# A change to a kernel

A Trainium2 kernel in raw Bass. Each change is traced through the code before it is run; then its result is given, and at the end why.

## The inputs

The reference program's inputs, by name, type and shape:

~~~text
x: float32 [2, 1024, 256]
ctx_768: float32 [2, 77, 192]
L0_attn_Wq: float32 [256, 256]
L0_attn_Wk: float32 [256, 256]
L0_attn_Wv: float32 [256, 256]
L0_attn_Wo: float32 [256, 256]
L0_attn_last_k_init: float32 [63, 16, 16]
L0_attn_last_v_init: float32 [63, 16, 16]
L0_xattn_w_q: float32 [256, 1024]
L0_xattn_w_k: float32 [192, 1024]
L0_xattn_w_v: float32 [192, 1024]
L0_xattn_w_out: float32 [1024, 256]
L0_xattn_b_out: float32 [256]
L0_ffn_shared_w1: float32 [256, 1024]
L0_ffn_shared_b1: float32 [1024]
L0_ffn_shared_w2: float32 [1024, 256]
L0_ffn_shared_b2: float32 [256]
L0_ffn_router_w: float32 [256, 8]
L0_ffn_router_b: float32 [8]
L0_ffn_exp_w1: float32 [8, 256, 1024]
L0_ffn_exp_b1: float32 [8, 1024]
L0_ffn_exp_w2: float32 [8, 1024, 256]
L0_ffn_exp_b2: float32 [8, 256]
~~~

## The kernel

This version passes the check below. Parts that the changes do not touch are left out, as marked.

~~~python
import numpy as np
import concourse.bass as bass
from concourse import mybir
from concourse.alu_op_type import AluOpType as ALU
ACT = mybir.ActivationFunctionType
AX = mybir.AxisListType
F32 = mybir.dt.float32
F32R = mybir.dt.float32r
BF16 = mybir.dt.bfloat16
I32 = mybir.dt.int32
U32 = mybir.dt.uint32
P = 128
# ... lines 13 to 15 left out
class Region:
    def __init__(self, nc, start, end):
        self.nc, self.at, self.end = nc, start, end
    def place(self, name, shape, dtype):
        size = int(np.prod(shape[1:])) * (2 if dtype == BF16 else 4)
        t = self.nc.alloc_sbuf_tensor_at(name, shape, dtype, offset=self.at)
        self.at += (size + 63) // 64 * 64
        assert self.at <= self.end, (name, self.at, self.end)
        return t
# ... lines 25 to 33 left out
def decoder_layer(nc, x, ctx, wq, wk, wv, wo, last_k, last_v, xq, xk, xv, xo, xb,
                  sw1, sb1, sw2, sb2, rw, rb, ew1, eb1, ew2, eb2, out):
    B, L, D = x.shape
    TOK = B * L
    NT = TOK // P
# ... lines 39 to 41 left out
    DC = D // P
    CK, CD = ctx.shape[1:]
# ... lines 44 to 46 left out
    HP = XA // P
# ... lines 48 to 50 left out
    E, _, FF = ew1.shape
    KF = FF // P
    BLOCKS = (2 * TOK) // P + E
    HROW = 32
    HG = H * HROW // P
    KW = P + W
    b1_rows = nc.dram_tensor("b1_rows", [3, E + 1, FF], BF16, kind="Internal").ap()
    b2_rows = nc.dram_tensor("b2_rows", [3, E + 2, D], BF16, kind="Internal").ap()
    slot_x = nc.dram_tensor("slot_x", [BLOCKS * P, D], F32, kind="Internal").ap()
    slot_y = nc.dram_tensor("slot_y", [BLOCKS * P, D], F32, kind="Internal").ap()
# ... lines 61 to 63 left out
    top = nc.sbuf_usable_end
    keep = Region(nc, base, base + 24 * 1024)
    X = keep.place("X", [P, NT, D], F32)
# ... lines 67 to 71 left out
    before = keep.place("before", [P, P], F32)
    rw_sb = keep.place("rw_sb", [P, DC, E], F32)
    rb_sb = keep.place("rb_sb", [1, E], F32)
    minus_half = keep.place("minus_half", [P, 1], F32)
    b_out = keep.place("b_out", [P, D], F32)
    zeros = keep.place("zeros", [P, D], F32)
    r1 = keep.at
    R1 = 48 * 1024
# ... lines 80 to 90 stand in the diff
    VWh = reg.place("VWh", [P, B, FC, D], F32R)
    VWl = reg.place("VWl", [P, B, FC, D], F32R)
    reg = Region(nc, r3, top)
# ... lines 94 to 99 left out
    qs = reg.place("qs", [P, H, 64], F32)
    ks = reg.place("ks", [P, H, 64], F32)
    r3b = reg.at
# ... lines 103 to 106 left out
    idle = Region(nc, r1 + 4 * WN, r2)
    qe = [idle.place(f"qe{i}", [P, H // 2, P], F32R) for i in range(2)]
    qo = [idle.place(f"qo{i}", [P, H // 2, P], F32R) for i in range(2)]
    kst = [idle.place(f"kst{i}", [P, H // 2, W + KW], F32R) for i in range(2)]
    V = [reg.place(f"V{i}", [P, H, HROW], F32) for i in range(2)]
    vprev = [reg.place(f"vprev{i}", [P, H, HROW], F32) for i in range(2)]
# ... lines 113 to 120 left out
    reg = Region(nc, r1, r2)
    wqT = reg.place("wqT", [P, HP, D], F32)
    xo_sb = reg.place("xo_sb", [P, HP, D], F32)
    KB = reg.place("KB", [P, B, HP, 2 * CK], F32)
# ... lines 125 to 128 left out
    reg = Region(nc, r3b, top)
    VZ = P + 2 * CK + P
    VB = reg.place("VB", [P, HP, B, VZ], F32)
    reg = Region(nc, r2, r3)
# ... lines 133 to 136 left out
    reg = Region(nc, r2 + 2 * 4 * B * DC * FL + 4 * B * FC * D, r3)
    bias1 = reg.place("bias1", [E + 1, FF], F32)
# ... lines 139 to 145 stand in the diff
    XN3c = reg.place("XN3c", [P, D], F32)
    xn2 = reg.place("xn2", [P, D], F32)
# ... lines 148 to 152 left out
    pth = reg.place("pth", [P, FC, P], F32R)
    ptl = reg.place("ptl", [P, FC, P], F32R)
# ... lines 155 to 170 stand in the diff
    run = [reg.place(f"run{i}", [P, NT, E], F32) for i in range(3)]
    pairs_i = reg.place("pairs_i", [1, 1], I32)
# ... lines 173 to 175 left out
    gate = reg.place("gate", [P, NT, 2], F32)
    destf = reg.place("destf", [P, 2, NT], F32)
    dest = reg.place("dest", [P, 2, NT], I32)
    iota8 = reg.place("iota8", [P, E], F32)
    iotab = reg.place("iotab", [1, BLOCKS], F32)
    counts = [reg.place(f"counts{i}", [P, E], F32) for i in range(4)]
    countsi = [reg.place(f"countsi{i}", [P, E], I32) for i in range(2)]
    owner8 = reg.place("owner8", [1, BLOCKS, E], F32)
    owner = [reg.place(f"owner{i}", [1, BLOCKS], F32) for i in range(2)]
# ... lines 185 to 192 stand in the diff
    rank_ps, total_ps = PQ[0][:, 0, 0:NT * E], PQ[0][:, 1, 0:NT * E]
    run0 = run[2][:, :, :]
    sems = {}
    def sem(name):
        sems[name] = nc.alloc_semaphore(name)
        return sems[name]
# ... lines 199 to 203 left out
    passed = sem("passed")
    def pass_waits(eng):
        eng.sem_inc(passed, 1)
    ld = {n: sem("ld_" + n) for n in ("x", "w4", "ctx", "last", "lastv", "xq", "xk", "xv", "xo", "bias",
# ... lines 208 to 213 stand in the diff
    wo_padded = sem("wo_padded")
    ks_hi, ks_lo, ks_dup = sem("ks_hi"), sem("ks_lo"), sem("ks_dup")
    a_names = ("ln", "xn", "xT", "xh", "xl", "qkv", "hi", "lo", "v", "qT", "qE", "qO", "kT",
               "kA", "kD", "pA", "pD", "S", "max", "exp", "tr", "ev0", "ev1", "pv", "rc", "rd", "rT", "rS", "on", "oh",
               "ol", "op", "x1")
    a = {n: sem("a_" + n) for n in a_names}
    a_vp = [sem("a_vp0"), sem("a_vp1")]
    a_k0 = sem("a_k0")
    c_names = ("ln", "xn", "xT", "xh", "xl", "S", "max", "sub", "exp", "sum", "rd", "nrm", "pT", "ph", "pl", "o",
               "x2", "bo", "ln3", "xn3", "x3c", "x3T", "x3", "lg", "lgc", "wh", "wl")
    c = {n: sem("c_" + n) for n in c_names}
    rt, rt_act, rt_pe, rt_idx, rt_done = (sem(n) for n in ("rt", "rt_act", "rt_pe", "rt_idx", "rt_done"))
    ld_raw, ld_raw_pool, w_split = sem("ld_raw"), sem("ld_raw_pool"), sem("w_split")
    zeroed, scattered, z_made = sem("zeroed"), sem("scattered"), sem("z_made")
    f_names = ("xT", "xh", "xl", "up", "act", "hT", "hh", "hl", "dn", "y")
# ... lines 229 to 235 stand in the diff
    block_ctx = nc.Block()
    block = block_ctx.__enter__()
# ... lines 238 to 242 left out
        return P if n < FC - 1 else FLAST
    @block.sync
# ... lines 245 to 251 stand in the diff
        for t, w, s in ((xk_sb, xk, "xk"), (xv_sb, xv, "xv")):
            sp.dma_start(t[:, 0, :], w[0:P, :]).then_inc(ld[s], 16)
            sp.dma_start(t[0:CD - P, 1, :], w[P:CD, :]).then_inc(ld[s], 16)
        sp.dma_start(xo_sb[:, :, :], xo.rearrange("(c p) n -> p c n", p=P)).then_inc(ld["xo"], 16)
        sp.dma_start(X[:, :, :], xf).then_inc(ld["x"], 16)
        sp.wait_ge(bias_split, 6)
        for r in range(3):
            sp.dma_start(b1_rows[r], bias1p[:, r, :]).then_inc(ld["brow"], 16)
            sp.dma_start(b2_rows[r], bias2p[:, r, :]).then_inc(ld["brow"], 16)
        sp.wait_ge(p_pe, CHUNKS)
        sp.dma_start(raw[:, 0:DC * FF].rearrange("p (c f) -> p c f", c=DC),
                     sw1.rearrange("(c p) f -> p c f", p=P)).then_inc(ld_raw, 16)
        sp.dma_start(raw[:, DC * FF:].rearrange("p (c n) -> p c n", c=KF),
                     sw2.rearrange("(c p) n -> p c n", p=P)).then_inc(ld_raw, 16)
        def prev_values(t, k):
# ... lines 267 to 273 stand in the diff
                src = V[1 - k % 2][W:P, :, :]
            for n in range(2):
                half = vprev[k % 2][n * W:(n + 1) * W, n:H:2, :]
                sp.dma_start(half, src[:, n:H:2, :]).then_inc(a_vp[k % 2], 16)
        with sp.Fori(0, B) as b:
            prev_values(b * TB, 0)
            prev_values(b * TB + 1, 1)
# ... lines 281 to 286 stand in the diff
            sp.dma_start(slot_tiles[bass.ds(t, 1)].rearrange("t p d -> p (t d)"), zeros[:, :]).then_inc(zeroed, 16)
        slot_out = slot_y.rearrange("(t p) d -> t p d", p=P)
        with sp.Fori(2 * NT, BLOCKS) as t:
            sp.dma_start(slot_out[bass.ds(t, 1)].rearrange("t p d -> p (t d)"), zeros[:, :]).then_inc(zeroed, 16)
        def raw_weights(e):
            sp.wait_ge(w_split, 2 * (e + 1))
            sp.dma_start(raw[:, 0:DC * FF].rearrange("p (c f) -> p c f", c=DC),
# ... lines 294 to 305 stand in the diff
        sp.wait_ge(c["x3c"], C + NT)
        with sp.Fori(0, NT // 2) as j:
# ... lines 308 to 313 stand in the diff
        def slots(i, par, on):
            if on[0]:
                sp.wait_ge(f["xT"], C + i - 1)
                sp.dma_start(xf_sb[par][:, :], slot_tiles[bass.ds(i - NT, 1)].rearrange("t p d -> p (t d)")).then_inc(f_x[par], 16)
            if on[2]:
                sp.wait_ge(f["y"], C + i - 1)
                sp.dma_start(slot_out[bass.ds(i - 2 - NT, 1)].rearrange("t p d -> p (t d)"), y_sb[par][:, :]).then_inc(f_st[par], 16)
        sweep(sp, NT, pairs, slots)
        sp.wait_ge(g_done, 16 * NT)
    @block.gpsimd
# ... lines 324 to 337 stand in the diff
            steps += 1
            ins.then_inc(made_steps, 1)
        pool.memset(zeros[:, :], 0.0).then_inc(z_made, 1)
        pool.wait_ge(z_made, 1)
        did(pool.memset(ident[:, :], 0.0))
        did(pool.memset(identb[:, :], 0.0))
        did(pool.memset(ones[:, :], 1.0))
        did(pool.memset(onesb[:, :], 1.0))
# ... lines 346 to 351 stand in the diff
        pool.wait_ge(made_steps, steps)
        for m in (ident, identb):
            did(pool.affine_select(out=m[:, :], in_=m[:, :], compare_op=ALU.not_equal, fill=1.0,
# ... lines 355 to 360 stand in the diff
            did(pool.affine_select(out=own, in_=own, compare_op=ALU.is_ge, fill=MASKED, base=0,
                                   pattern=[[-1, P]], channel_multiplier=1))
        did(pool.affine_select(out=prev, in_=prev, compare_op=ALU.is_ge, fill=MASKED, base=-1,
                               pattern=[[0, 2], [1, W]], channel_multiplier=-1))
        pool.wait_ge(made_steps, steps)
# ... lines 366 to 375 stand in the diff
        pool.wait_ge(ld["lastv"], 32)
        pool.wait_ge(ld["last"], 16)
        pool.sem_inc(made, 1)
        pool.wait_ge(ks_hi, 1)
        pool.tensor_copy(ks[0:W, :, 32:48], ks[0:W, :, 0:16]).then_inc(ks_dup, 1)
        pool.wait_ge(p_pe, CHUNKS)
# ... lines 382 to 407 stand in the diff
        pool.wait_ge(a["x1"], C + NT)
        pool.wait_ge(ld_raw, 32)
        def cross(i, par, on):
# ... lines 411 to 414 left out
            if on[1]:
                t = i - 1
                pool.wait_ge(c["xn"], C + t + 1)
                xt = X[:, bass.ds(t, 1), :].rearrange("p t d -> p (t d)")
                pool.tensor_tensor(xt, xt, b_out[:, :], ALU.add).then_inc(c["bo"], 1)
                part = bass.ds(t * (WN // NT), WN // NT)
                high, low = wts[:, 0, 0, part], wts[:, 0, 1, part]
                pool.tensor_copy(high, raw[:, part]).then_inc(c["wh"], 1)
                pool.wait_ge(c["wh"], C + t + 1)
                pool.tensor_tensor(low, raw[:, part], high.bitcast(F32), ALU.subtract).then_inc(c["wl"], 1)
            if on[1]:
                pool.wait_ge(c["rd"], C + t + 1)
                pr = prob2[1 - par][:, :, :]
                pool.tensor_tensor(pr, pr, den2[:, 1, :].unsqueeze(2).broadcast_to([P, XH, CK]), ALU.mult).then_inc(c["nrm"], 1)
# ... lines 429 to 431 left out
        pool.wait_ge(c["x2"], C + NT)
# ... lines 433 to 436 left out
        pool.iota(iotab[:, :], pattern=[[1, BLOCKS]], base=0, channel_multiplier=0,
                  allow_small_or_imprecise_dtypes=True).then_inc(rt_idx, 1)
        pool.wait_ge(rt_idx, 2)
        split_weights(1)
        pool.wait_ge(zeroed, 16 * (2 * BLOCKS - 2 * NT))
        pool.wait_ge(rt_done, 1)
        for t in range(NT):
# ... lines 444 to 456 stand in the diff
                pool.dma_start(raw[:, 0:DC * FF].rearrange("p (c f) -> p c f", c=DC),
                               ew1[g].rearrange("(c p) f -> p c f", p=P)).then_inc(ld_raw_pool, 16)
                pool.dma_start(raw[:, DC * FF:].rearrange("p (c n) -> p c n", c=KF),
                               ew2[g].rearrange("(c p) n -> p c n", p=P)).then_inc(ld_raw_pool, 16)
        pairs = pool.value_load(ends[0:1, E:E + 1], min_val=NT, max_val=BLOCKS // 2)
        pool.wait_ge(f_st[0], pairs * 16 + C)
# ... lines 463 to 474 stand in the diff
    BANKS = ((PQ[0][:, 0, :], 0, 6), (PQ[0][:, 1, :], 6, 12), (PQ[1][:, 0, :], 12, XH))
# ... lines 476 to 485 left out
    def tile_of(t):
        return X[:, bass.ds(t, 1), :].rearrange("p t d -> p (t d)")
# ... lines 488 to 504 left out
    def twice(keys):
        return keys.unsqueeze(2).broadcast_to([P, keys.shape[1], 2, W])
# ... lines 507 to 509 left out
    def _(pe):
        def begins(n):
            if n >= 4:
# ... lines 513 to 519 stand in the diff
            for n in range(3):
                for r in range(DC):
# ... lines 522 to 531 left out
        pe.wait_ge(ld["ctx"], 16)
# ... lines 533 to 544 left out
        pe.wait_ge(ld["xq"], 16)
# ... lines 546 to 554 left out
        for first, w_sb, s in ((CH_K, xk_sb, "xk"), (CH_V, xv_sb, "xv")):
            pe.wait_ge(ld[s], 32)
            for ch in range(2):
                ps = begins(first + ch)
                for p in range(4):
                    o = ps[:, p // 2, p % 2 * B * CK:(p % 2 + 1) * B * CK]
                    at = (4 * ch + p) * P
# ... lines 562 to 566 left out
        for n in range(8):
            b, ch, half = n // 4, n // 2 % 2, n % 2
            ps = begins(CH_A + n)
            for p in range(4):
                last = pe.matmul(ps[:, p // 2, p % 2 * 2 * CK:(p % 2 + 1) * 2 * CK],
                                 wqT[:, 4 * half + p, ch * P:(ch + 1) * P], KB[:, b, 4 * half + p, :],
                                 start=True, stop=True)
            last.then_inc(p_pe, 1)
        pe.wait_ge(ld["xo"], 16)
        pe.wait_ge(p_act, CH_V + 2)
        pe.wait_ge(p_dve, CH_V + 2)
        for n, (b, c0) in enumerate(VW_CH):
            ps = begins(CH_VW + n)
            for ch in range(c0, min(c0 + 4, FC)):
# ... lines 581 to 583 left out
                for p in over:
                    at = P + ch * P - 2 * CK * p
                    last = pe.matmul(o, VB[:, p, b, at:at + M], xo_sb[:, p, :],
                                     start=p == over[0], stop=p == over[-1])
# ... lines 588 to 594 stand in the diff
                    for s in ("qE", "qO", "kA", "kD"):
                        pe.wait_ge(a[s], C + i)
# ... lines 597 to 605 left out
                pe.matmul(ps[:, KW:2 * KW], qo[1 - par][:, u, :], kst[1 - par][:, u, 0:KW],
# ... lines 607 to 616 left out
            def output(w):
# ... lines 618 to 625 left out
                at = w % 8
# ... lines 627 to 633 left out
            for u in range(8):
# ... lines 635 to 648 left out
                if on[2] and u == 1:
                    pe.wait_ge(a["rd"], C + i - 1)
                    pe.wait_ge(a["x1"], C + i - 2)
# ... lines 652 to 688 left out
        pe.wait_ge(a["x1"], C + NT)
        def cross(i, par, on):
# ... lines 691 to 730 left out
            if on[3]:
# ... lines 732 to 736 left out
                for ch in range(DC):
                    last = pe.matmul(cross_l, x3t[:, ch, :], rw_sb[:, ch, :], start=False, stop=ch == 1)
                last.then_inc(c["lg"], 1)
            if on[2]:
                batch = bass.ds((i - 2) // TB, 1)
                pe.wait_ge(c["x2"], C + i - 2)
                for k, (c0, c1) in enumerate(TCH):
# ... lines 744 to 749 left out
        pe.wait_ge(ld["small"], 48)
# ... lines 751 to 754 left out
        def experts(routed):
            def body(i, par, on):
                def weights_of(block, rows):
                    if not routed:
                        return (lambda part, lo, n: wts[:, 0, part, lo:lo + n]), (lambda n, at: rows[0:3, at:at + n])
# ... lines 760 to 766 stand in the diff
                            lambda n, at: rows[0:3, bass.ds(stage * width + at, n)])
                if on[1]:
                    weight, bias = weights_of(i - 1, b1r)
# ... lines 770 to 773 left out
                    for n in range(2):
                        pe.matmul(ps[:, n, :], onesb[0:3, :], bias(512, n * 512), start=True, stop=False)
                    for ch in range(DC):
                        for part in range(2):
                            for n in range(2):
                                pe.matmul(ps[:, n, :], fxh[:, ch, :], weight(part, ch * FF + n * 512, 512), start=False, stop=False)
                        for n in range(2):
                            last = pe.matmul(ps[:, n, :], fxl[:, ch, :], weight(0, ch * FF + n * 512, 512), start=False, stop=ch == 1)
# ... lines 782 to 788 left out
                if on[2]:
                    weight, bias = weights_of(i - 2, b2r)
                    pe.wait_ge(f["hl"], C + (i - 1) * 2)
                    pe.wait_ge(f["y"], C + i - 2)
                    pe.matmul(down_y, onesb[0:3, :], bias(D, 0), start=True, stop=False)
                    for k in range(KF):
                        last = split_product(pe, down_y, (hth[:, k, :], htl[:, k, :]),
                                             [weight(part, DC * FF + k * D, D) for part in range(2)], False, k == KF - 1)
                    last.then_inc(f["dn"], 1)
# ... lines 798 to 805 left out
        pe.wait_ge(ld["b1r"], 32)
# ... lines 807 to 809 left out
        pairs = pe.value_load(ends[0:1, E:E + 1], min_val=NT, max_val=BLOCKS // 2)
        sweep(pe, NT, pairs, experts(True))
    @block.scalar
# ... lines 813 to 819 stand in the diff
            copy(WTh[:, ch, :], PQ[CH_WT + ch][:, :, :].rearrange("p a n -> p (a n)")[:, 0:3 * D]).then_inc(p_act, 1)
# ... lines 821 to 825 left out
        copy(kinit[:, 0:4, :], PQ[CH_KI % 4][:, 0, 0:4 * W].rearrange("p (a w) -> p a w", a=4)).then_inc(p_act, 1)
# ... lines 827 to 832 stand in the diff
                for q in range(2):
                    for r in range(2):
# ... lines 835 to 837 left out
                        if first == CH_K:
                            last = copy(KB[half, :, p, r * CK:(r + 1) * CK], src, XD ** -0.5)
                        else:
                            last = copy(VB[half, p, :, P + r * CK:P + (r + 1) * CK], src)
# ... lines 842 to 847 left out
        for n, (b, c0) in enumerate(VW_CH):
# ... lines 849 to 852 left out
            else:
                copy(VWh[:, b, c0, :], ps[:, 0, 0:D])
# ... lines 855 to 861 stand in the diff
                n, is_on, _ = unit(i, par, on, w)
                if is_on and w % 2:
# ... lines 864 to 877 left out
                if on[0] and u == 3:
# ... lines 879 to 881 left out
                    for m, at, scale in ((qs[:, :, 0:32], 0, DH ** -0.5), (ks[:, :, :], D, 1.0)):
# ... lines 883 to 886 left out
                    copy(V[par][:, :, 0:DH], self_qkv[:, 1, 0:D].rearrange("p (h d) -> p h d", h=H)).then_inc(a["v"], 1)
# ... lines 888 to 908 left out
        act.wait_ge(a["x1"], C + NT)
        def cross(i, par, on):
# ... lines 911 to 925 left out
            if on[1]:
# ... lines 927 to 930 left out
                for h in range(h0, h1):
                    last = nc.scalar.activation(prob2[1 - par][:, h, :], ps[:, h * CK:(h + 1) * CK], ACT.Exp,
                                                bias=negm2[:, h:h + 1], accum_out=den2[:, 0, h:h + 1])
# ... lines 934 to 940 left out
        def experts(routed):
            def body(i, par, on):
# ... lines 943 to 949 left out
                if on[2] and routed:
                    act.wait_ge(f["dn"], C + i - 1)
                    act.wait_ge(f_st[par], (i - par - 2 - NT) * 8 + C)
                    copy(y_sb[par][:, :], down_y).then_inc(f["y"], 1)
                if on[1]:
                    for n in range(2):
                        act.wait_ge(f["hT"], C + (i - 1) * 2 + n + 1)
                        copy(hth[:, 4 * n:4 * n + 4, :], down_t[:, n, :].rearrange("p (a n) -> p a n", a=4)).then_inc(f["hh"], 1)
# ... lines 958 to 960 left out
        pairs = act.value_load(ends[0:1, E:E + 1], min_val=NT, max_val=BLOCKS // 2)
        sweep(act, NT, pairs, experts(True))
        for t in range(NT):
            act.wait_ge(g_add, 2 * (t + 1))
            act.dma_start(of[:, t, :], X[:, t, :]).then_inc(g_done, 16)
    @block.vector
    def _(dve):
        def less_high(o, whole, high):
            return dve.tensor_tensor(o, whole, high.bitcast(F32), ALU.subtract)
        steps = 0
        def step(ins):
            nonlocal steps
# ... lines 973 to 980 stand in the diff
        dve.wait_ge(ld["bias"], 80)
        for whole, parts in ((bias1, bias1p), (bias2, bias2p)):
# ... lines 983 to 999 left out
        dve.tensor_copy(kinit[:, 4:8, :], PQ[CH_KI % 4][:, 1, 0:4 * W].rearrange("p (a w) -> p a w", a=4)).then_inc(p_dve, 1)
# ... lines 1001 to 1006 stand in the diff
                for q in range(2):
                    for r in range(2):
# ... lines 1009 to 1011 left out
                        if first == CH_K:
                            last = dve.tensor_scalar(KB[half, :, p, r * CK:(r + 1) * CK], src, XD ** -0.5, None, ALU.mult)
                        else:
                            last = dve.tensor_copy(VB[half, p, :, P + r * CK:P + (r + 1) * CK], src)
# ... lines 1016 to 1022 left out
        dve.wait_ge(ld["brow"], 96)
        for n, (b, c0) in enumerate(VW_CH):
# ... lines 1025 to 1033 left out
        def layer_norm_steps(o, tile, st, s, free):
# ... lines 1035 to 1037 left out
            def variance(t):
# ... lines 1039 to 1042 left out
                dve.tensor_scalar(st[:, 7:8], st[:, 7:8], EPS, None, ALU.add).then_inc(s, 1)
            def normalized(t):
                dve.wait_ge(s, C + t * 4 + 4)
                dve.wait_ge(free, C + t)
# ... lines 1047 to 1053 stand in the diff
                w = u - 2
                n, is_on, _ = unit(i, par, on, w)
# ... lines 1056 to 1059 left out
                if on[2] and u == 0:
# ... lines 1061 to 1064 left out
                    dve.tensor_copy(rden[:, :, :], den[:, par, :].unsqueeze(2).broadcast_to([P, H, HROW])).then_inc(a["rd"], 1)
# ... lines 1066 to 1068 left out
                if on[2] and u == 3:
                    dve.wait_ge(a["pv"], C + (i - 1) * 8)
                    dve.wait_ge(a["rS"], C + i - 1)
                    dve.tensor_tensor(o_sb[:, :, :], self_o, o_sb[:, :, :], ALU.mult).then_inc(a["on"], 1)
# ... lines 1073 to 1075 left out
                if on[0] and u == 3:
# ... lines 1077 to 1079 left out
                    less_high(ks[:, :, 16:32], self_qkv[:, 0, D:2 * D].rearrange("p (h d) -> p h d", h=H), ks[:, :, 0:16]).then_inc(a["lo"], 1)
# ... lines 1081 to 1086 left out
                if on[0] and u == 5:
                    dve.wait_ge(a["qT"], C + i + 1)
                    dve.tensor_copy(qo[par][64:P, :, :].rearrange("p (a c) n -> p a (c n)", a=2), self_qkv[64:P, :, :]).then_inc(a["qO"], 1)
                if on[1]:
                    n, _, _ = unit(i, par, on, u)
                    dve.wait_ge(a["S"], n + 1)
                    dve.tensor_reduce(negm[:, 1 - par, 2 * u:2 * u + 2], self_s[:, u % 2, 0:2 * KW].rearrange("p (n k) -> p n k", n=2),
                                      AX.X, ALU.max, negate=True).then_inc(a["max"], 1)
                if on[2] and u == 6:
                    dve.wait_ge(a["op"], C + i - 1)
                    xt = tile_of(i - 2)
                    dve.tensor_tensor(xt, self_m[:, 0:D], xt, ALU.add).then_inc(a["x1"], 1)
# ... lines 1099 to 1110 left out
        dve.wait_ge(a["x1"], C + NT)
        dve.wait_ge(ld["small"], 48)
        def cross(i, par, on):
            if on[3]:
# ... lines 1115 to 1118 left out
                dve.tensor_tensor(xt, cross_o, xt, ALU.add).then_inc(c["x2"], 1)
                dve.wait_ge(c["x2"], C + t + 1)
# ... lines 1121 to 1129 left out
            if on[3]:
                dve.wait_ge(c["xn3"], C + t + 1)
                dve.tensor_copy(XN3[:, bass.ds(t, 1), :].rearrange("p t d -> p (t d)"), XN3c[:, :]).then_inc(c["x3c"], 1)
            if on[1]:
                dve.wait_ge(c["exp"], C + (i - 1) * 2)
                for k, (ps, h0, h1) in enumerate(BANKS):
                    dve.wait_ge(c["S"], C + (i - 1) * 3 + k + 1)
                    dve.tensor_reduce(negm2[:, h0:h1], ps[:, 0:(h1 - h0) * CK].rearrange("p (h k) -> p h k", k=CK),
                                      AX.X, ALU.max, negate=True).then_inc(c["max"], 1)
                dve.wait_ge(c["max"], C + i * 3)
                dve.wait_ge(c["pT"], C + (i - 2) * 3)
                for ps, h0, h1 in BANKS[1:]:
                    dve.tensor_tensor(prob2[1 - par][:, h0:h1, :], ps[:, 0:(h1 - h0) * CK].rearrange("p (h k) -> p h k", k=CK),
                                      negm2[:, h0:h1].unsqueeze(2).broadcast_to([P, h1 - h0, CK]), ALU.add).then_inc(c["sub"], 1)
# ... lines 1144 to 1155 left out
            if on[1]:
# ... lines 1157 to 1159 left out
                dve.tensor_reduce(den2[:, 0, h1:XH], prob2[1 - par][:, h1:XH, :], AX.X, ALU.add).then_inc(c["sum"], 1)
                dve.wait_ge(c["sum"], C + i)
                dve.reciprocal(den2[:, 1, :], den2[:, 0, :]).then_inc(c["rd"], 1)
            if on[3]:
                dve.wait_ge(c["lg"], C + i - 2)
                dve.tensor_copy(logits[:, bass.ds(i - 3, 1), :].rearrange("p t e -> p (t e)"), cross_l).then_inc(c["lgc"], 1)
# ... lines 1166 to 1169 left out
        def route(ins):
            nonlocal done
            done += 1
            ins.then_inc(rt, 1)
            dve.wait_ge(rt, done)
# ... lines 1175 to 1215 left out
        route(dve.tensor_scalar(countsi[1][:, :], countsi[0][:, :], P.bit_length() - 1, None, ALU.arith_shift_right))
        route(dve.tensor_copy(counts[3][:, :], countsi[1][:, :]))
        route(dve.tensor_copy(counts[0][:, :], counts[3][:, :]))
        at, span = 0, 1
        while span < E:
            dve.tensor_copy(counts[1 - at][:, 0:span], counts[at][:, 0:span])
            route(dve.tensor_tensor(counts[1 - at][:, span:E], counts[at][:, span:E], counts[at][:, 0:E - span], ALU.add))
            at, span = 1 - at, span * 2
        end, first = counts[at][:, :], counts[2][:, :]
        route(dve.tensor_tensor(first, end, counts[3][:, :], ALU.subtract))
        route(dve.tensor_scalar(first, first, float(P), None, ALU.mult))
        route(dve.tensor_tensor(dest8, run[src][:, :, :], run0, ALU.subtract))
        route(dve.tensor_tensor(dest8, rank_ps.rearrange("p (t e) -> p t e", e=E), dest8, ALU.add))
        route(dve.tensor_tensor(dest8, dest8, first.unsqueeze(1).broadcast_to([P, NT, E]), ALU.add))
        for k, hot in enumerate((hot0, hot1)):
            route(dve.tensor_tensor(hot, hot, dest8, ALU.mult))
            route(dve.tensor_reduce(destf[:, k, :], hot, AX.X, ALU.add))
        route(dve.tensor_copy(dest[:, :, :], destf[:, :, :]))
        route(dve.tensor_tensor(owner8[:, :, :], iotab[:, :].unsqueeze(2).broadcast_to([1, BLOCKS, E]),
                                end[0:1, :].unsqueeze(1).broadcast_to([1, BLOCKS, E]), ALU.is_ge))
# ... lines 1236 to 1242 stand in the diff
        route(dve.tensor_scalar(pairs_i[:, :], ends[0:1, E:E + 1], 1, None, ALU.arith_shift_right))
        dve.tensor_copy(ends[0:1, E:E + 1], pairs_i[:, :]).then_inc(rt_done, 1)
        def experts(routed):
            def body(i, par, on):
# ... lines 1247 to 1249 left out
                if on[2] and not routed:
                    dve.wait_ge(f["dn"], C + i - 1)
                    xt = tile_of(i - 2)
                    dve.tensor_tensor(xt, down_y, xt, ALU.add).then_inc(f["y"], 1)
                if on[1]:
                    for n in range(2):
                        dve.wait_ge(f["hh"], C + (i - 1) * 2 + n + 1)
                        less_high(htl[:, 4 * n:4 * n + 4, :], down_t[:, n, :].rearrange("p (a n) -> p a n", a=4),
                                  hth[:, 4 * n:4 * n + 4, :]).then_inc(f["hl"], 1)
            return body
        sweep(dve, 0, NT // 2, experts(False))
        dve.wait_ge(rt_done, 1)
# ... lines 1262 to 1271 stand in the diff
        'L0_xattn_b_out', 'L0_ffn_shared_w1', 'L0_ffn_shared_b1', 'L0_ffn_shared_w2', 'L0_ffn_shared_b2',
        'L0_ffn_router_w', 'L0_ffn_router_b', 'L0_ffn_exp_w1', 'L0_ffn_exp_b1', 'L0_ffn_exp_w2',
        'L0_ffn_exp_b2']
_OUTS = [((2, 1024, 256), 'float32')]
def kernel(**inputs):
# ... lines 1277 to 1286 left out
    for i, (shape, dtype) in enumerate(_OUTS):
# ... lines 1288 to 1292 left out
~~~

## The check

Each version is built for the chip and then run in the instruction-level simulator with its race detector on. The run must end, and the outputs must be finite and agree with the reference within bounds. A version can fail by a data race, a semaphore race, a deadlock, NaN or inf, wrong values, a read of memory that it has not written, or a refusal by the build. The simulator fills memory that was never written with NaN and refuses most reads of bytes that still belong to an earlier tile. The race detector takes semaphore waits and drains, with what follows from them, as order. Queue order serves between TensorE's matmuls and transposes, except in the row-tile case below; on another engine it does not order a compute instruction's write after an earlier compute instruction's read, whatever the distance. It also counts as data races, when nothing orders them, two engines on one PSUM bank and 32-partition quadrant, reads included; two matmuls from different row tiles of one tiling mode into one bank and quadrant; and two Pool instructions in which different Q7 cores both read or both write the same 16 partitions, the cores being counted from each operand's start partition. A wait on an engine's compute instruction covers its earlier compute instructions. Most reads of SBUF or PSUM bytes last written under another tensor's name are refused, padding included.

## Change 1, to the kernel above

~~~diff
--- before.py
+++ after.py
@@ -80,11 +80,13 @@
     r2 = r1 + R1
     R2 = 157 * 512
     r3 = r2 + R2
+    PLACES = 3
     WN = 2 * KF * D
     reg = Region(nc, r1, r3)
     raw = reg.place("raw", [P, WN], F32)
-    wts = reg.place("wts", [P, 2, 2, WN], F32R)
-    after_wts = reg.at
+    wts = reg.place("wts", [P, PLACES, 2, WN], F32R)
+    hth = reg.place("hth", [P, KF, P], F32R)
+    htl = reg.place("htl", [P, KF, P], F32R)
     reg = Region(nc, r2, r3)
     Ah = reg.place("Ah", [P, B, DC, FL], F32R)
     Al = reg.place("Al", [P, B, DC, FL], F32R)
@@ -139,7 +141,8 @@
     bias1p = reg.place("bias1p", [E + 1, 3, FF], BF16)
     bias2 = reg.place("bias2", [E + 2, D], F32)
     bias2p = reg.place("bias2p", [E + 2, 3, D], BF16)
-    reg = Region(nc, r3, top)
+    top2 = (top - 2 * (E + 1) * FF) // 64 * 64
+    reg = Region(nc, r3, top2)
     XN3 = reg.place("XN3", [P, NT, D], F32)
     r3c = reg.at
     logits = reg.place("logits", [P, NT, E], F32)
@@ -155,16 +158,13 @@
     x3t = reg.place("x3t", [P, DC, P], F32)
     stats2 = reg.place("stats2", [P, 16], F32)
     stats3 = reg.place("stats3", [P, 16], F32)
-    reg = Region(nc, after_wts, r3)
-    b1r = reg.place("b1r", [3, (E + 1) * FF], BF16)
-    reg = Region(nc, r3c + NT * E * 4, top)
+    b1r = Region(nc, top2, top).place("b1r", [3, (E + 1) * FF], BF16)
+    reg = Region(nc, r3c + NT * E * 4, top2)
     b2r = reg.place("b2r", [3, (E + 2) * D], BF16)
     xf_sb = [reg.place(f"xf{i}", [P, D], F32) for i in range(2)]
     fxh = reg.place("fxh", [P, DC, P], F32R)
     fxl = reg.place("fxl", [P, DC, P], F32R)
     hact = reg.place("hact", [P, FF], F32)
-    hth = reg.place("hth", [P, KF, P], F32R)
-    htl = reg.place("htl", [P, KF, P], F32R)
     y_sb = [reg.place(f"y{i}", [P, D], F32) for i in range(2)]
     e8 = [reg.place(f"e8_{i}", [P, NT, E], F32) for i in range(6)]
     s16 = [reg.place(f"s16_{i}", [P, NT], F32) for i in range(4)]
@@ -185,8 +185,8 @@
     stage_of = reg.place("stage_of", [1, BLOCKS], I32)
     place_of = reg.place("place_of", [1, BLOCKS], I32)
     ends = reg.place("ends", [1, E + 1], I32)
-    ya = [reg.place(f"ya{i}", [P, D], F32) for i in range(2)]
-    yb = [reg.place(f"yb{i}", [P, D], F32) for i in range(2)]
+    ya = Region(nc, r3, r3c).place("ya", [P, NT, D], F32)
+    yb = Region(nc, r1, r1 + 4 * WN).place("yb", [P, NT, D], F32)
     PQ = [nc.alloc_psum_tensor(f"PQ{i}", [P, 2, 512], F32) for i in range(4)]
     RT_SHIFTED, RT_SEL = 2, 10
     sel = e8[4][:, :, :]
@@ -208,6 +208,8 @@
                                       "small", "brow", "b1r")}
     made = sem("made")
     made_steps = sem("made_steps")
+    v_made = sem("v_made")
+    kv_made = sem("kv_made")
     p_pe, p_act, p_dve = sem("p_pe"), sem("p_act"), sem("p_dve")
     p_steps = sem("p_steps")
     bias_split = sem("bias_split")
@@ -229,7 +231,7 @@
     f = {n: sem("f_" + n) for n in f_names}
     f_x = [sem("f_x0"), sem("f_x1")]
     f_st = [sem("f_st0"), sem("f_st1")]
-    g_y = [sem("g_y0"), sem("g_y1")]
+    g_y = [sem(f"g_y{t}") for t in range(NT)]
     g_add, g_done, g_mid = sem("g_add"), sem("g_done"), sem("g_mid")
     credited = [*a.values(), *c.values(), *f.values(), *a_vp, *f_st]
     C = CREDIT
@@ -245,7 +247,7 @@
     def _(sp):
         for n, w in enumerate((wq, wk, wv, wo)):
             sp.dma_start(w4[:, n, :, :], w.rearrange("(c p) i -> p c i", p=P)).then_inc(ld["w4"], 16)
-        sp.wait_ge(made_steps, 9)
+        sp.wait_ge(made_steps, 10)
         sp.dma_start(lastk[1:W, :, :], last_k).then_inc(ld["last"], 16)
         sp.dma_start(ctx_sb[:, :, :], ctx.rearrange("b k d -> k b d")).then_inc(ld["ctx"], 16)
         sp.dma_start(xq_sb[:, :, :], xq.rearrange("(c p) n -> p c n", p=P)).then_inc(ld["xq"], 16)
@@ -267,7 +269,8 @@
             sp.wait_ge(a["pv"], C + 8 * t - 8)
             pass_waits(sp)
             if k == 0:
-                sp.wait_ge(made, 9)
+                sp.wait_ge(made, 3)
+                sp.wait_ge(v_made, 6)
                 src = vinit[W:P, :, :]
             else:
                 sp.wait_ge(a["v"], C + t)
@@ -281,6 +284,9 @@
             with sp.Fori(1, TB // 2) as j:
                 prev_values(b * TB + j * 2, 2)
                 prev_values(b * TB + j * 2 + 1, 3)
+        sp.wait_ge(a["x1"], C + NT)
+        sp.wait_ge(ld["brow"], 16 * 6)
+        sp.dma_start(b1r[:, :], b1_rows.rearrange("r e f -> r (e f)")).then_inc(ld["b1r"], 16)
         sp.wait_ge(z_made, 1)
         slot_tiles = slot_x.rearrange("(t p) d -> t p d", p=P)
         with sp.Fori(0, BLOCKS) as t:
@@ -294,12 +300,9 @@
                          ew1[e].rearrange("(c p) f -> p c f", p=P)).then_inc(ld_raw, 16)
             sp.dma_start(raw[:, DC * FF:].rearrange("p (c n) -> p c n", c=KF),
                          ew2[e].rearrange("(c p) n -> p c n", p=P)).then_inc(ld_raw, 16)
-        sp.wait_ge(c["x2"], C + NT)
-        sp.wait_ge(ld["brow"], 16 * 6)
-        sp.dma_start(b1r[:, :], b1_rows.rearrange("r e f -> r (e f)")).then_inc(ld["b1r"], 16)
+        raw_weights(0)
         sp.wait_ge(c["lgc"], C + NT)
         sp.dma_start(b2r[:, :], b2_rows.rearrange("r e f -> r (e f)")).then_inc(ld["b1r"], 16)
-        raw_weights(0)
         def load_shared(i, par):
             sp.wait_ge(f["xT"], C + i - 1)
             sp.dma_start(xf_sb[par][:, :], XN3[:, bass.ds(i, 1), :].rearrange("p t d -> p (t d)")).then_inc(f_x[par], 16)
@@ -308,6 +311,7 @@
             load_shared(j * 2, 0)
             load_shared(j * 2 + 1, 1)
         raw_weights(1)
+        raw_weights(2)
         sp.wait_ge(scattered, 16 * 2 * NT)
         sp.wait_ge(rt_done, 1)
         pairs = sp.value_load(ends[0:1, E:E + 1], min_val=NT, max_val=BLOCKS // 2)
@@ -324,14 +328,6 @@
     def _(pool):
         for s in credited:
             pool.sem_inc(s, C)
-        pool.dma_start(bias1[0:1, :], sb1.rearrange("(o n) -> o n", o=1)).then_inc(ld["bias"], 16)
-        pool.dma_start(bias1[1:E + 1, :], eb1).then_inc(ld["bias"], 16)
-        pool.dma_start(bias2[0:1, :], sb2.rearrange("(o n) -> o n", o=1)).then_inc(ld["bias"], 16)
-        pool.dma_start(bias2[1:E + 1, :], eb2).then_inc(ld["bias"], 16)
-        pool.dma_start(bias2[E + 1:E + 2, :], xb.rearrange("(o n) -> o n", o=1)).then_inc(ld["bias"], 16)
-        pool.dma_start(rw_sb[:, :, :], rw.rearrange("(c p) e -> p c e", p=P)).then_inc(ld["small"], 16)
-        pool.dma_start(rb_sb[:, :], rb.rearrange("(o n) -> o n", o=1)).then_inc(ld["small"], 16)
-        pool.dma_start(b_out[:, :], xb.rearrange("(o n) -> o n", o=1).broadcast_to([P, D])).then_inc(ld["small"], 16)
         steps = 0
         def did(ins):
             nonlocal steps
@@ -346,6 +342,8 @@
         did(pool.memset(before[:, :], 1.0))
         did(pool.memset(minus_half[:, :], -0.5))
         did(pool.memset(window[:, :], 0.0))
+        did(pool.memset(qs[:, :, :], 0.0))
+        did(pool.memset(ks[:, :, :], 0.0))
         did(pool.memset(lastk[:, :, :], 0.0))
         did(pool.memset(vinit[:, :, :], 0.0))
         did(pool.memset(wo_pad[:, :, :, :], 0.0))
@@ -355,6 +353,14 @@
                                    base=0, pattern=[[-1, P]], channel_multiplier=1))
         did(pool.affine_select(out=before[:, :], in_=before[:, :], compare_op=ALU.is_gt, fill=0.0,
                                base=0, pattern=[[1, P]], channel_multiplier=-1))
+        pool.dma_start(bias1[0:1, :], sb1.rearrange("(o n) -> o n", o=1)).then_inc(ld["bias"], 16)
+        pool.dma_start(bias1[1:E + 1, :], eb1).then_inc(ld["bias"], 16)
+        pool.dma_start(bias2[0:1, :], sb2.rearrange("(o n) -> o n", o=1)).then_inc(ld["bias"], 16)
+        pool.dma_start(bias2[1:E + 1, :], eb2).then_inc(ld["bias"], 16)
+        pool.dma_start(bias2[E + 1:E + 2, :], xb.rearrange("(o n) -> o n", o=1)).then_inc(ld["bias"], 16)
+        pool.dma_start(rw_sb[:, :, :], rw.rearrange("(c p) e -> p c e", p=P)).then_inc(ld["small"], 16)
+        pool.dma_start(rb_sb[:, :], rb.rearrange("(o n) -> o n", o=1)).then_inc(ld["small"], 16)
+        pool.dma_start(b_out[:, :], xb.rearrange("(o n) -> o n", o=1).broadcast_to([P, D])).then_inc(ld["small"], 16)
         owns = window[:, 0:P], window[:, P + 2 * W:]
         prev = window[:, P:P + 2 * W].rearrange("p (n w) -> p n w", n=2)
         for own in owns:
@@ -366,10 +372,6 @@
         for own in owns:
             did(pool.affine_select(out=own, in_=own, compare_op=ALU.is_ge, fill=MASKED, base=W - 1,
                                    pattern=[[1, P]], channel_multiplier=-1))
-        did(pool.memset(qs[:, :, :], 0.0))
-        did(pool.memset(ks[:, :, :], 0.0))
-        did(pool.memset(KB[:, :, :, :], 0.0))
-        did(pool.memset(VB[:, :, :, :], 0.0))
         pool.wait_ge(made_steps, steps)
         pool.dma_start(vinit[1:W, :, 0:DH], last_v).then_inc(ld["lastv"], 16)
         pool.dma_start(vinit[W + 1:P, :, 0:DH], last_v).then_inc(ld["lastv"], 16)
@@ -382,26 +384,18 @@
         pool.wait_ge(p_act, CHUNKS)
         pool.wait_ge(ks_dup, 1)
         for i in range(2):
-            pool.memset(V[i][:, :, :], 0.0).then_inc(made, 1)
-        for i in range(2):
-            pool.wait_ge(made, 3 + 2 * i)
             pool.memset(qe[i][64:P, :, :].bitcast(F32), 0.0).then_inc(made, 1)
-            pool.wait_ge(made, 4 + 2 * i)
-            pool.memset(qo[i][0:64, :, :].bitcast(F32), 0.0).then_inc(made, 1)
-        pool.wait_ge(made, 7)
-        for i in range(2):
-            pool.memset(vprev[i][:, :, :], 0.0).then_inc(made, 1)
         def inverse_deviation(st, s, t):
             pool.wait_ge(s, C + t * 4 + 3)
             pool.tensor_tensor(st[:, 8:9], st[:, 7:8], minus_half[:, :], ALU.pow).then_inc(s, 1)
         with pool.Fori(0, NT) as t:
             inverse_deviation(stats, a["ln"], t)
         def split_weights(g):
-            if g <= 2:
+            if g <= PLACES:
                 pool.wait_ge(ld_raw, 32 * (g + 1))
             else:
-                pool.wait_ge(ld_raw_pool, 32 * (g - 2))
-            high, low = wts[:, g % 2, 0, :], wts[:, g % 2, 1, :]
+                pool.wait_ge(ld_raw_pool, 32 * (g - PLACES))
+            high, low = wts[:, g % PLACES, 0, :], wts[:, g % PLACES, 1, :]
             pool.tensor_copy(high, raw[:, :]).then_inc(w_split, 1)
             pool.wait_ge(w_split, 2 * g + 1)
             pool.tensor_tensor(low, raw[:, :], high.bitcast(F32), ALU.subtract).then_inc(w_split, 1)
@@ -444,13 +438,14 @@
             for k in range(2):
                 pool.indirect_dma_start(slot_x, bass.IndirectOffsetOnAxis(dest[:, k, t:t + 1], 0),
                                         XN3[:, t, :], None).then_inc(scattered, 16)
-        for g in range(2, E + 1):
-            if g == 2:
-                pool.wait_ge(f["dn"], C + NT)
-            else:
-                e = pool.value_load(ends[0:1, g - 3:g - 2], min_val=0, max_val=BLOCKS)
+        split_weights(2)
+        for g in range(PLACES, E + 1):
+            if g > PLACES:
+                e = pool.value_load(ends[0:1, g - PLACES - 1:g - PLACES], min_val=0, max_val=BLOCKS)
                 pool.wait_ge(f["dn"], e + (C + NT))
                 pass_waits(pool)
+            else:
+                pool.wait_ge(f["dn"], C + NT)
             split_weights(g)
             if g < E:
                 pool.wait_ge(w_split, 2 * (g + 1))
@@ -463,12 +458,9 @@
         pool.wait_ge(f_st[1], pairs * 16 + C)
         pass_waits(pool)
         for t in range(NT):
-            if t >= 2:
-                pool.wait_ge(g_add, 2 * (t - 1))
-            pool.indirect_dma_start(ya[t % 2][:, :], None, slot_y,
-                                    bass.IndirectOffsetOnAxis(dest[:, 0, t:t + 1], 0)).then_inc(g_y[t % 2], 16)
-            pool.indirect_dma_start(yb[t % 2][:, :], None, slot_y,
-                                    bass.IndirectOffsetOnAxis(dest[:, 1, t:t + 1], 0)).then_inc(g_y[t % 2], 16)
+            for k, y in enumerate((ya, yb)):
+                pool.indirect_dma_start(y[:, t, :], None, slot_y,
+                                        bass.IndirectOffsetOnAxis(dest[:, k, t:t + 1], 0)).then_inc(g_y[t], 16)
     self_qkv, self_s, self_t = PQ[0], PQ[1], PQ[2]
     self_o = PQ[3][:, 0, :].rearrange("p (g n) -> p g n", g=HG)
     self_m = PQ[3][:, 1, :]
@@ -513,7 +505,7 @@
                 pe.wait_ge(p_act, n - 3)
                 pe.wait_ge(p_dve, n - 3)
             return PQ[n % 4]
-        pe.wait_ge(made, 1)
+        pe.wait_ge(made_steps, 15)
         pe.wait_ge(ld["w4"], 64)
         for ch in range(DC):
             ps = begins(CH_WT + ch)
@@ -588,7 +580,8 @@
             last.then_inc(p_pe, 1)
         pe.wait_ge(p_act, CHUNKS)
         pe.wait_ge(p_dve, CHUNKS)
-        pe.wait_ge(made, 9)
+        pe.wait_ge(made, 3)
+        pe.wait_ge(v_made, 6)
         def self_attention(i, par, on, starts=0):
             def scores(u):
                 if u == 0:
@@ -760,7 +753,7 @@
                     width = FF if rows is b1r else D
                     at_block = bass.ds(block - NT, 1)
                     stage = pe.value_load(stage_of[0:1, at_block], min_val=1, max_val=E)
-                    place = pe.value_load(place_of[0:1, at_block], min_val=0, max_val=1)
+                    place = pe.value_load(place_of[0:1, at_block], min_val=0, max_val=PLACES - 1)
                     if rows is b1r:
                         pe.wait_ge(w_split, stage * 2 + 2)
                     return (lambda part, lo, n: wts[:, bass.ds(place, 1), part, lo:lo + n].rearrange("p o n -> p (o n)"),
@@ -813,7 +806,8 @@
     def _(act):
         def copy(o, i, scale=1.0):
             return nc.scalar.activation(o, i, ACT.Copy, scale=scale)
-        act.wait_ge(made, 1)
+        act.wait_ge(made_steps, 15)
+        act.wait_ge(ld["last"], 16)
         copy(ks[0:W, :, 0:16].bitcast(F32R), lastk[:, :, :]).then_inc(ks_hi, 1)
         for ch in range(DC):
             act.wait_ge(p_pe, CH_WT + ch + 1)
@@ -827,6 +821,7 @@
         for ch in range(2):
             act.wait_ge(p_pe, CH_WQ + ch + 1)
             copy(wqT[:, 4 * ch:4 * ch + 2, :], PQ[(CH_WQ + ch) % 4][:, 0, :].rearrange("p (a d) -> p a d", a=2)).then_inc(p_act, 1)
+        act.wait_ge(kv_made, 2)
         for first in (CH_K, CH_V):
             for ch in range(2):
                 act.wait_ge(p_pe, first + ch + 1)
@@ -855,7 +850,8 @@
                 last = copy(VWh[0:FLAST, b, c0 + 1, :], ps[0:FLAST, 0, D:2 * D])
             last.then_inc(p_act, 1)
         act.wait_ge(p_pe, CHUNKS)
-        act.wait_ge(made, 9)
+        act.wait_ge(made, 3)
+        act.wait_ge(v_made, 6)
         def self_attention(i, par, on, starts=0):
             for u in range(8):
                 w = u - 2
@@ -973,8 +969,10 @@
             steps += 1
             ins.then_inc(p_steps, 1)
             dve.wait_ge(p_steps, steps)
+        dve.memset(KB[:, :, :, :], 0.0).then_inc(kv_made, 1)
+        dve.memset(VB[:, :, :, :], 0.0).then_inc(kv_made, 1)
         dve.wait_ge(ld["w4"], 64)
-        dve.wait_ge(made_steps, 10)
+        dve.wait_ge(made_steps, 12)
         dve.tensor_copy(wo_pad[:, :, :, 0:DH], w4[:, 3, :, :].rearrange("p c (h d) -> p c h d", h=H)).then_inc(wo_padded, 1)
         dve.wait_ge(ks_hi, 1)
         less_high(ks[0:W, :, 16:32], lastk[:, :, :], ks[0:W, :, 0:16]).then_inc(ks_lo, 1)
@@ -1001,6 +999,7 @@
         for ch in range(2):
             dve.wait_ge(p_pe, CH_WQ + ch + 1)
             dve.tensor_copy(wqT[:, 4 * ch + 2:4 * ch + 4, :], PQ[(CH_WQ + ch) % 4][:, 1, :].rearrange("p (a d) -> p a d", a=2)).then_inc(p_dve, 1)
+        dve.wait_ge(kv_made, 2)
         for first in (CH_K, CH_V):
             for ch in range(2):
                 dve.wait_ge(p_pe, first + ch + 1)
@@ -1047,7 +1046,12 @@
                 return dve.tensor_scalar(o, tile(t), st[:, 6:7], st[:, 8:9], ALU.subtract, ALU.mult)
             return moments, variance, normalized
         dve.wait_ge(p_pe, CHUNKS)
-        dve.wait_ge(made, 9)
+        for i in range(2):
+            dve.memset(V[i][:, :, :], 0.0).then_inc(v_made, 1)
+            dve.memset(vprev[i][:, :, :], 0.0).then_inc(v_made, 1)
+            dve.memset(qo[i][0:64, :, :].bitcast(F32), 0.0).then_inc(v_made, 1)
+        dve.wait_ge(made, 3)
+        dve.wait_ge(v_made, 6)
         dve.wait_ge(ld["x"], 16)
         def self_attention(i, par, on, starts=0):
             for u in range(8):
@@ -1236,7 +1240,13 @@
         route(dve.tensor_reduce(owner[0][:, :], owner8[:, :, :], AX.X, ALU.add))
         route(dve.tensor_scalar(owner[0][:, :], owner[0][:, :], float(E - 1), 1.0, ALU.min, ALU.add))
         route(dve.tensor_copy(stage_of[:, :], owner[0][:, :]))
-        route(dve.tensor_scalar(place_of[:, :], stage_of[:, :], 1, None, ALU.bitwise_and))
+        assert PLACES == 3 and all(g * 11 // 32 == g // 3 for g in range(E + 1))
+        route(dve.tensor_scalar(owner[1][:, :], owner[0][:, :], 11.0, None, ALU.mult))
+        route(dve.tensor_copy(place_of[:, :], owner[1][:, :]))
+        route(dve.tensor_scalar(place_of[:, :], place_of[:, :], 5, None, ALU.arith_shift_right))
+        route(dve.tensor_copy(owner[1][:, :], place_of[:, :]))
+        route(dve.scalar_tensor_tensor(owner[1][:, :], owner[1][:, :], -3.0, owner[0][:, :], ALU.mult, ALU.add))
+        route(dve.tensor_copy(place_of[:, :], owner[1][:, :]))
         route(dve.tensor_copy(ends[0:1, 0:E], end[0:1, :]))
         route(dve.tensor_scalar(owner[1][0:1, 0:1], end[0:1, E - 1:E], 1.0, None, ALU.add))
         route(dve.tensor_copy(ends[0:1, E:E + 1], owner[1][0:1, 0:1]))
@@ -1262,10 +1272,10 @@
         pairs = dve.value_load(ends[0:1, E:E + 1], min_val=NT, max_val=BLOCKS // 2)
         sweep(dve, NT, pairs, experts(True))
         for t in range(NT):
-            dve.wait_ge(g_y[t % 2], 32 * (t // 2 + 1))
-            dve.scalar_tensor_tensor(X[:, t, :], ya[t % 2][:, :], gate[:, t, 0:1], X[:, t, :], ALU.mult, ALU.add).then_inc(g_add, 1)
+            dve.wait_ge(g_y[t], 32)
+            dve.scalar_tensor_tensor(X[:, t, :], ya[:, t, :], gate[:, t, 0:1], X[:, t, :], ALU.mult, ALU.add).then_inc(g_add, 1)
             dve.wait_ge(g_add, 2 * t + 1)
-            dve.scalar_tensor_tensor(X[:, t, :], yb[t % 2][:, :], gate[:, t, 1:2], X[:, t, :], ALU.mult, ALU.add).then_inc(g_add, 1)
+            dve.scalar_tensor_tensor(X[:, t, :], yb[:, t, :], gate[:, t, 1:2], X[:, t, :], ALU.mult, ALU.add).then_inc(g_add, 1)
     block_ctx.__exit__(None, None, None)
 _INS = ['x', 'ctx_768', 'L0_attn_Wq', 'L0_attn_Wk', 'L0_attn_Wv', 'L0_attn_Wo', 'L0_attn_last_k_init',
         'L0_attn_last_v_init', 'L0_xattn_w_q', 'L0_xattn_w_k', 'L0_xattn_w_v', 'L0_xattn_w_out',
~~~

### Trace

1. The diff in order.
 - `wts` gets 3 places; `hth`/`htl` follow it in r1..r3; `b1r` goes to top2..top, with later regions capped at `top2`.
 - `ya`/`yb` become [P, NT, D] over r3..r3c and over `raw`.
 - New `v_made` and `kv_made`; one `g_y` per tile.
 - SP: `made_steps` 10; `made` 3 plus `v_made` 6; `b1r` loaded after `x1`; `raw_weights(0)` earlier; `raw_weights(2)` added.
 - Pool: bias DMAs later, `qs`/`ks` memsets earlier, KB/VB/V/vprev/qo memsets gone, `split_weights` modulo 3, unthrottled gathers.
 - PE, ACT, DVE: new waits; DVE gains the memsets, the modulo-3 `place_of` and the new combine reads.

2. Sizes. KF=8 and D=256 give WN=4096. E=8, NT=16, XH=16. CK=77 fits R2: Ah+Al is 39424 and VWh+VWl is 40960, total 80384. The r1..r3 region holds 49152+80384=129536 bytes. `raw` 16384, `wts` 98304, `hth`+`htl` 8192 make 122880, which fits.

3. Does the r3..top2 area still fit? `r1` is `keep.at`, not base+24K. With the unseen keep lines taken as two fp32 and two bf16 squares plus `window`, keep is about 21440 bytes, so r3 is about 150976 above base. The Trainium skill's SBUF page gives roughly 208 KiB usable, 212992. Less `b1r` at 18432, about 43600 remain.
 - Cross phase: XN3 16384, logits 512, XN3c+xn2 2048, pth+ptl 10240, x3t 1024, stats 128. The omitted lines plausibly hold two 1024-byte splits, prob2 9856 and 192 of small tiles. Sum 42432.
 - Expert phase: 16896 + b2r 5120 + xf 2048 + fx 2048 + hact 4096 + y 2048 + e8 3072 + s16 256 + run 1536 + about 4350 of small tiles, near 41470.
 Both fit, the first with under 2 KiB to spare. Base and the hidden placements are unseen, so some risk stays.

4. `made_steps` order: ident 1, identb 2, ones 3, onesb 4, before 5, minus_half 6, window 7, qs 8, ks 9, lastk 10, vinit 11, wo_pad 12, the ident selects 13 and 14, before 15. SP waits 10 before the load into `lastk`, DVE 12 before `wo_pad`, PE 15 before using identities. ACT waits 15 and `ld["last"]` 16, so both its `ks` target and its `lastk` source are ready. All constants match.

5. `made`: one `sem_inc`, then two `qe` memsets, total 3. Waiters use 3, and this covers the window masks and the `lastv` load. `v_made`: two trips of V, vprev, qo, total 6. SP, PE, ACT and DVE all wait 6. The two adjacent Pool memsets both start at partition 64, so the same Q7 cores serve the same partitions. The next full-width Pool operation waits `a["ln"]`, which DVE raises only after `made` 3. No core conflict.

6. Can the DVE memsets of V, vprev and qo hit live bytes, as the wait right before them is only `p_pe` CHUNKS? V and vprev lie over VB, qo over the tail of KB and over `xk_sb`. PE is the last reader of all of these, and PE had waited on `p_act` and `p_dve` at CH_V+2. ACT's last copies write VWh in r2..r3, which is disjoint. Closed by PE's completed chunks.

7. KB and VB memsets now start DVE's stream. Both DVE and ACT wait `kv_made` 2 before the first K copy, so the same-engine write after write is ordered too. PE learns of the zero padding through `p_dve`. A tile under VB that is live this early would already have been harmed by Pool's old memset; KB's neighbours in its region are separate placements.

8. `b1r` at the top replaces self-attention bytes. SP waits `a["x1"]` C+16, the last result of that phase, and `brow` 96. Cross buffers stop at `top2`. `b2r` still waits `lgc`. PE still needs `ld["b1r"]` 32, the sum of both loads.

9. Weight pipeline. `ld_raw` is 32 for shared, 64, 96, 128 after `raw_weights(0..2)`. `split_weights(1)` waits 64, (2) waits 96, (3) waits 128; g=4 waits `ld_raw_pool` 32. SP's reloads wait `w_split` 2, 4, 6. SP reaches `raw_weights(2)` before its `scattered` wait, while Pool has issued the scatters before `split_weights(2)`, so there is no cycle.
 Reuse: g=3 takes place 0 after all 16 shared downs. g=4 takes place 1 after ends[0], the end of stage 1. g=8 takes place 2 after ends[4], the end of stage 5. Each is the stage that last held the place.

10. Places 1 and 2 and `hth`/`htl` cover Ah..VWl. Pool has waited `x2` C+16 before writing them. ACT writes `hth` after `hT`, behind all PE cross work; DVE writes `htl` after `hh`. PE's earlier reads are complete by then.

11. `place_of`: owner 1..8 times 11, shifted by 5, gives 0,0,1,1,1,2,2,2. Owner minus three times that gives 1,2,0,1,2,0,1,2. The values are small exact integers, every operation goes through `route`, and PE's bound is PLACES-1=2. `owner[1]` is rewritten before its next use.

12. `ya` overwrites XN3. The shared loads and the scatters finished before routed stores began, and Pool waits both `f_st` semaphores first.
 `yb` overwrites `raw`. Does the final `low` subtraction of g=8 still read `raw`? Pool itself does not wait `w_split` 18. A routed block of stage 8 makes PE wait `stage * 2 + 2` = 18, and its result passes through `y` and the store to `f_st`. This needs a stage-8 block, which an expert with tokens, or a padding block, supplies. Ordinary inputs give one.

13. Each `g_y[t]` receives exactly two DMAs and is waited at 32, the full count the DMA page of the Trainium skill requires. The 32 gathers have separate destinations, so dropping the `g_add` throttle exposes no buffer. DVE reads ya and yb under the names the gathers wrote. Fourteen more semaphores leave the total well under 256.

14. No failure follows from the printed lines. The riskiest new access is the `yb` gather over `raw`, closed by `pe.wait_ge(w_split, stage * 2 + 2)` through `f_st`; next is the tight space below `top2`. The forecast is a pass.

Verdict before the run: it passes the check (chance of passing: 80 in 100).

### Result

The version passed the check.

## Why change 1 passed

A near version failed with a semaphore race:

~~~text
SemaphoreRace: DVE (I-8488) waits for semaphore $215 g_y0 >= 32, which can be met by Pool (I-947) (incremented it to 16), Pool (I-950) (incremented it to 32) and also by Pool (I-983) (incremented it to 112), Pool (I-986) (incremented it to 128): on hardware the wait may pass after either.
~~~

From that version to this one:

~~~diff
--- before.py
+++ after.py
@@ -232,5 +232,5 @@
     f_x = [sem("f_x0"), sem("f_x1")]
     f_st = [sem("f_st0"), sem("f_st1")]
-    g_y = [sem("g_y0"), sem("g_y1")]
+    g_y = [sem(f"g_y{t}") for t in range(NT)]
     g_add, g_done, g_mid = sem("g_add"), sem("g_done"), sem("g_mid")
     credited = [*a.values(), *c.values(), *f.values(), *a_vp, *f_st]
@@ -461,5 +461,5 @@
             for k, y in enumerate((ya, yb)):
                 pool.indirect_dma_start(y[:, t, :], None, slot_y,
-                                        bass.IndirectOffsetOnAxis(dest[:, k, t:t + 1], 0)).then_inc(g_y[t % 2], 16)
+                                        bass.IndirectOffsetOnAxis(dest[:, k, t:t + 1], 0)).then_inc(g_y[t], 16)
     self_qkv, self_s, self_t = PQ[0], PQ[1], PQ[2]
     self_o = PQ[3][:, 0, :].rearrange("p (g n) -> p g n", g=HG)
@@ -1273,5 +1273,5 @@
         sweep(dve, NT, pairs, experts(True))
         for t in range(NT):
-            dve.wait_ge(g_y[t % 2], 32 * (t // 2 + 1))
+            dve.wait_ge(g_y[t], 32)
             dve.scalar_tensor_tensor(X[:, t, :], ya[:, t, :], gate[:, t, 0:1], X[:, t, :], ALU.mult, ALU.add).then_inc(g_add, 1)
             dve.wait_ge(g_add, 2 * t + 1)
~~~

The easiest place to break was the final combine. The throttle `pool.wait_ge(g_add, 2 * (t - 1))` is gone, so Pool can issue all 32 gathers without waiting for DVE.

In the near version, even tiles shared `g_y0`. Tiles 0, 2, 4 and 6 raise it to 32, 64, 96 and 128. The message says that DVE's wait for 32 can be met by I-947 and I-950, and also by I-983 and I-986, whose counts 112 and 128 are those of tile 6. A wait meant for tile 0 could then pass on a later tile's completions. The kernel before the change also shared two semaphores, but its throttle held tile 2's gathers until `g_add` reached 2, after DVE had passed tile 0's wait.

Here `then_inc(g_y[t], 16)` gives each semaphore exactly two increments, and `dve.wait_ge(g_y[t], 32)` needs both in full. The separate columns `ya[:, t, :]` and `yb[:, t, :]` remove buffer reuse, the throttle's other duty.

The deciding rule is in the message, and the DMA page of the Trainium skill agrees: two DMAs in flight on one semaphore can fill each other's count, so a wait for less than the total of those in flight does not show which have landed; the page advises one semaphore per in-flight slot.

On a chip. No chip run of this version is shown, and a pass in the simulator leaves that open.

The trace in hindsight. The forecast was right. Step 13 decided it: two DMAs per `g_y[t]`, waited at 32, with separate destinations. It did not spell out the race that a shared semaphore would bring.

Step 13's "Fourteen more semaphores" is false: `g_y` grows by 14, and `v_made` and `kv_made` make 16. Its "well under 256" was not supported either, as the message numbers `g_y0` $215.

Step 3 guessed hidden placements, and step 7 leaned on the old Pool memset for tiles not printed. The pass settles that the regions fit and that the new KB and VB memsets raise no fault in the simulator. Step 12's doubt about a run with no stage-8 block is not run.

To carry over. When a change removes the wait that throttles a series of DMAs, check the completion semaphores as well as the buffers: a semaphore shared by tiles now in flight together lets a later tile's increments meet an earlier tile's wait.
